# A change to a kernel

A Trainium2 kernel in raw Bass. Each change is traced through the code before it is run; then its result is given, and at the end why.

## The inputs

From the reference program:

~~~python
kernel_name = 'mk_vit_tower_d2_tok_img1024_r4_d8ce14'
~~~

The reference program's inputs, by name, type and shape:

~~~text
x: float32 [16, 3, 96, 96]
L0_tok_W_lin: float32 [256, 768]
L0_tok_b_lin: float32 [256]
L0_tok_class_token: float32 [1, 1, 256]
L0_tok_position_embeddings: float32 [1, 37, 256]
L0_attn_w_q: float32 [256, 1024]
L0_attn_w_k: float32 [256, 1024]
L0_attn_w_v: float32 [256, 1024]
L0_attn_w_o: float32 [1024, 256]
L0_attn_rel_bias_table: float32 [32, 16]
L0_ffn_router_w: float32 [7, 256]
L0_ffn_w_gate: float32 [7, 256, 1024]
L0_ffn_w_up: float32 [7, 256, 1024]
L0_ffn_w_down: float32 [7, 1024, 256]
L0_ffn_sw_gate: float32 [1, 256, 1024]
L0_ffn_sw_up: float32 [1, 256, 1024]
L0_ffn_sw_down: float32 [1, 1024, 256]
L1_attn_W_delta: float32 [256, 256]
L1_attn_b_delta: float32 [256]
L1_attn_W_value: float32 [256, 256]
L1_attn_b_value: float32 [256]
L1_ffn_W_r: float32 [256, 256]
L1_ffn_W_k: float32 [256, 256]
L1_ffn_W_v: float32 [256, 256]
L1_ffn_mu_r: float32 [256]
L1_ffn_mu_k: float32 [256]
~~~

## The kernel

This version passes the check below. Parts that the changes do not touch are left out, as marked.

~~~python
import math
from contextlib import ExitStack
import numpy as np
import concourse.bass as bass
from concourse import mybir
F32 = mybir.dt.float32
F32R = mybir.dt.float32r
ACT = mybir.ActivationFunctionType
ALU = mybir.AluOpType
AX = mybir.AxisListType
P = 128
B = 16
# ... lines 13 to 15 left out
T = NP + 1
N = B * T
D = 256
KD = D // P
FP = 3 * PATCH * PATCH
KF = FP // P
HEADS = 16
# ... lines 23 to 26 left out
REL = 2 * T - 1
MR = 48
HID = 1024
KH = HID // P
# ... lines 31 to 33 left out
NC = N // C
# ... lines 35 to 50 left out
W1 = KD * HID
# ... lines 52 to 71 left out
def pat(a, off, *dims):
    return bass.AP(a.tensor, a.offset + off, [list(a.ap[0])] + [list(d) for d in dims])
def vit_tower(nc, blocks, par, const, table, w_q, w_k, w_v, w_o, w_gate, w_up, w_down, w_l1, out):
    ctx = ExitStack()
    with ctx:
# ... lines 77 to 80 left out
        ws = sb("w_stage", 3 * W1)
        vreg = sb("v_region", PAIRS * INNER)
        hT = sb("hT", KD * N)
# ... lines 84 to 97 left out
        ones = sb("ones_over_d", P)
        zero = sb("zeros", P)
        blank = sb("blank_rows", 2 * D)
        small = sb("small", 24)
# ... lines 102 to 144 left out
        gh_h, gh_l = cr[:, 0:KH * SLOTS], cr[:, KH * SLOTS:2 * KH * SLOTS]
        G, R = KD * SLOTS, ST * D
        r0 = 2 * KH * SLOTS
        def xg(e):
            o = 2 * KH * SLOTS + (e % 2) * 2 * R
            return cr[:, o:o + G], cr[:, o + R:o + R + G]
        yw = 2 * KH * SLOTS + (E % 2) * 2 * R
# ... lines 152 to 158 left out
        XW = B * (T + 1)
# ... lines 160 to 175 left out
        L1AT = (HID // 2, HID + HID // 2, W1 + HID // 2, W1 + HID + HID // 2)
        def last_w(i, k, m):
            o = (L1AT[i] if i < 4 else 2 * W1 + KH // 2 * D) + k * D + m * P
            return ws[:, o:o + P]
        tmp = [vreg[:, o:o + KD * N] for o in [L1W + k * KD * N for k in range(4)] + [0, KD * N]]
# ... lines 181 to 184 left out
        bias_t = ptb[0:HEADS, 0:REL]
# ... lines 186 to 190 left out
        def route_bank(t):
            return 7 if t < TA else 6
        count_i = ctx.enter_context(nc.sbuf_tensor("count_i", [P, 1], mybir.dt.int32))
# ... lines 194 to 200 stand in the diff
            "d_zero d_rows d_x1 d_x2 xt_mm xt_ok sel_set pos_mm count_set rows_set acc_ok "
            "g_mm g_silu g_mul g_hi g_lo xg_mm g_xh g_xl g_y y_ok r_scaled mixed spread_mm hot_ok slot_ok yw_hi yw_lo merged "
            "b_mm b_silu b_mul b_hi b_lo b_dn "
            "rt_mm rt_shift rt_exp dve_chain comb_set cb_mm cb_ev "
            "up_lo dn0_hi dn0_lo gu_mm silu_ok gate_mul "
# ... lines 206 to 214 left out
        PARTS = HALVES + ("dn",)
        d_e = {n: sem(f"d_{n}") for n in PARTS}
        hi_e = {n: sem(f"hi_{n}") for n in PARTS}
        lo_e = {n: sem(f"lo_{n}") for n in PARTS}
# ... lines 219 to 230 left out
        def piece(a, n, rows=KH):
            if n == "dn":
                return a[:, 2 * W1:2 * W1 + rows * D]
            return pat(a[:], (n[0] == "u") * W1 + int(n[1]) * (HID // 2), [HID, KD], [1, HID // 2])
        def tokens(t):
            return min(P, N - t * P)
        def columns(a, p, h):
            return pat(a[:], p * W1 + h * (INNER // 2), [INNER, KD], [1, INNER // 2])
        def unit(u):
            return (u // KH, u % KH) if u < KH else (1, u - KH + KH * C - FRONT if u < FRONT else u - FRONT)
# ... lines 241 to 256 left out
        def mean_bank(L, c):
            if L == 2:
                return bank(4 + 2 * c, NC)
            if (L, c) == (0, 1):
                return bank(7, NC)
            return bank(6, NC, P) if L == 1 and c == 1 else bank(2 * c, NC)
# ... lines 263 to 267 left out
        def rows_of(a, c, m):
            return a[:, m * N + c * NC:m * N + (c + 1) * NC]
        block = ctx.enter_context(nc.Block())
        @block.sync
        def _(sp):
# ... lines 273 to 281 left out
            def gather_tokens(g, *pieces):
                at = 0
                for o, n in pieces:
                    sp.dma_start(pat(xv, 2 * KD * P * (g - 3) + at, [P, 2 * KD], [1, n]).bitcast(F32),
                                 pat(xs[:], o, [NT, 2 * KD], [1, n]).bitcast(F32)).then_inc(s["d_xv"], 16)
                    at += n
            def part(p):
                return ws[:, p * W1:(p + 1) * W1]
            def rows(w, k):
                return w.rearrange("(k p) n -> p k n", p=P)
            sp.dma_start(part(2).rearrange("p (k n) -> p k n", k=KD), rows(w_v, KD)).then_inc(d_w[2], 16)
            sp.dma_start(part(1).rearrange("p (k n) -> p k n", k=KD), rows(w_k, KD)).then_inc(d_w[1], 16)
            sp.dma_start(part(0).rearrange("p (k n) -> p k n", k=KD), rows(w_q, KD)).then_inc(d_w[0], 16)
# ... lines 295 to 302 stand in the diff
                             bass.AP(brows.tensor, brows.offset + T - 1, [[REL - 1, MR], [MR * REL, HEADS], [1, T]])
                             ).then_inc(s["d_bias"], 16)
            sp.wait_ge(w_lo[2], 1)
            sp.wait_ge(s["up_lo"], 1)
# ... lines 307 to 319 left out
            move(0, 1, 0, evicted_rows(0, T, MR))
            evicted(1)
            move(0, 2, VR - MR, evicted_rows(1, T2 - MR, MR))
# ... lines 323 to 325 left out
            sp.wait_ge(s["gap_set"], 4)
            evicted(2)
            move(1, 4, VR - MR, evicted_rows(2, T2 - MR, MR))
            move_torn(2, 0)
            evicted(3)
            move(0, 1, T2, evicted_rows(3, 0, MR))
            move(0, 2, 0, evicted_rows(3, T, MR))
            move(1, 4, 0, evicted_rows(3, T2, MR))
# ... lines 334 to 336 left out
            move(1, 6, VR - MR, evicted_rows(4, T2 - MR, MR))
            def load(n, e, rows=KH):
                x = e % NX
                if n == "dn":
                    sp.dma_start(piece(ws, n, rows).rearrange("p (k n) -> p k n", k=rows),
                                 w_down[x].rearrange("(k p) n -> p k n", p=P)[:, 0:rows, :]).then_inc(d_e[n], 16)
                else:
                    w, j = (w_gate if n[0] == "g" else w_up), int(n[1])
                    sp.dma_start(piece(ws, n),
                                 w[x].rearrange("(k p) n -> p k n", p=P)[:, :, j * (HID // 2):(j + 1) * (HID // 2)]
                                 ).then_inc(d_e[n], 16)
            def fill_rows(i):
# ... lines 349 to 354 stand in the diff
            sp.wait_ge(s["const_set"], 4)
            fill_rows(0)
            sp.wait_ge(w_lo[0], 1)
            sp.wait_ge(s["up_lo"], 3)
# ... lines 359 to 369 left out
            sp.wait_ge(s["sc_ev"], 10)
            fill_rows(3)
            sp.wait_ge(s["sc_ev"], 11)
            load("u1", 0)
# ... lines 374 to 387 stand in the diff
                         slot_rows(xrows, 1, E - 1)).then_inc(s["d_x2"], 16)
            for n in HALVES:
                reload(n, 2)
            for e in range(2, E):
                reload("dn", e)
                for n in HALVES:
                    reload(n, e + 1)
            reload("dn", E)
            reload("g0", NX)
            reload("u0", NX)
            sp.wait_ge(lo_e["g1"], NX)
            sp.wait_ge(lo_e["u1"], NX)
            sp.dma_start(pat(ws[:], L1AT[0], [HID, 4], [1, KD * D]),
                         w_l1[:, 0:4 * KD * D].rearrange("p (i n) -> p i n", i=4)).then_inc(s["d_l1"], 16)
            reload("dn", NX, KH // 2)
            sp.dma_start(ws[:, 2 * W1 + KH // 2 * D:2 * W1 + KH // 2 * D + KD * D],
                         w_l1[:, 4 * KD * D:L1W]).then_inc(s["d_l1"], 16)
            def send(m0, m1, c):
                sp.dma_start(out.rearrange("(m p) n -> p m n", p=P)[:, m0:m1, c * NC:(c + 1) * NC],
                             chunk(tmp[5], c)[:, m0:m1, :]).then_inc(s["d_out"], 16)
# ... lines 408 to 415 left out
        def _(pool):
            g = nc.gpsimd
            g.memset(zero[:], 0.0).then_inc(s["const_set"], 1)
            g.memset(ones[:], 1.0 / D).then_inc(s["const_set"], 1)
            g.memset(eps[:], EPS).then_inc(s["const_set"], 1)
            for a in (xnf, xh, xl):
                g.memset(pat(a[:], N, [NT, KD], [1, NT - N]).bitcast(F32), 0.0).then_inc(s["pad_set"], 1)
            g.memset(bias[0:QR, :], 0.0).then_inc(s["gap_set"], 1)
            g.memset(sreg[0:QR, 0:3 * SC], 0.0).then_inc(s["gap_set"], 1)
            g.memset(blank[0:SP, :], 0.0).then_inc(s["const_set"], 1)
            for pair in (PPC + 1, PPC + 2):
                g.memset(v_all[0:VR, pair * INNER:(pair + 1) * INNER], 0.0).then_inc(s["gap_set"], 1)
            def half_low(n, e):
                pool.wait_ge(hi_e[n], e + 1)
                for k in range(KD):
                    o = W1 + k * HID + int(n[1]) * (HID // 2)
                    r = slice(o, o + HID // 2)
                    w = g.tensor_tensor(wl[:, r], ws[:, r], wh[:, r].bitcast(F32), ALU.subtract)
                w.then_inc(lo_e[n], 1)
            def down_low(e, rows=KH):
                pool.wait_ge(hi_e["dn"], e + 1)
                for k in range(0, rows, 2):
                    r = slice(2 * W1 + k * D, 2 * W1 + (k + 2) * D)
                    w = g.tensor_tensor(wl[:, r], ws[:, r], wh[:, r].bitcast(F32), ALU.subtract)
                w.then_inc(lo_e["dn"], 1)
            for p in (2, 1, 0):
# ... lines 442 to 445 left out
                for k in range(KD):
                    o = p * W1 + k * INNER + h * (INNER // 2)
# ... lines 448 to 450 left out
            for t in range(2 * HP + 1):
# ... lines 452 to 456 left out
                if t >= 1:
# ... lines 458 to 460 left out
                    g.tensor_tensor(sc, sc, pat(stat[0:QR, :], (u % 3) * 24 + 16, [1, 8], [0, T]),
                                    ALU.mult).then_inc(s["normed"], 1)
# ... lines 463 to 470 left out
            for k in range(KD):
                if k == 1:
                    pool.wait_ge(s["gate_mul"], 1)
                r = slice(W1 + k * HID + HID // 2, W1 + (k + 1) * HID)
                w = g.tensor_tensor(wl[:, r], ws[:, r], wh[:, r].bitcast(F32), ALU.subtract)
            w.then_inc(lo_e["u1"], 1)
# ... lines 477 to 505 left out
            with pool.Else():
                def dense_expert(e):
                    def weigh(u):
                        pool.wait_ge(s["gate_mul"], e * 16 + (u + 1 - BACK))
                        pool.wait_ge(s["hid_lo"], e * 16 + (u - 1 - BACK))
                        g.tensor_tensor(wprod_b[:, (u % 2) * NC:(u % 2 + 1) * NC],
                                        prod_b[:, (u % 2) * NC:(u % 2 + 1) * NC],
                                        cbe[:, (u // 8) * NC:(u // 8 + 1) * NC], ALU.mult).then_inc(s["weighted"], 1)
# ... lines 514 to 537 left out
                g.memset(small[:, 16:17], 0.0).then_inc(s["xg_mm"], E - 1)
                half_low("u0", NX)
                down_low(NX, KH // 2)
            for c in range(C):
                for m in range(KD):
                    pool.wait_ge(s["ln_xn"], 8 + 2 * c + m)
                    g.tensor_scalar(pat(tmp[4], m * N + c * NC, [T, BC], [1, T]),
                                    pat(xnf[:], m * XW + c * BC * (T + 1), [T + 1, BC], [1, T]),
                                    small[:, 4 + m:5 + m], None, ALU.mult).then_inc(s["mixr_mul"], 1)
            for i, (m, c) in enumerate(MC[:3]):
                r = slice(m * N + c * NC, m * N + (c + 1) * NC)
                pool.wait_ge(s["gated"], i + 1)
                g.tensor_tensor(tmp[5][:, r], hT[:, r], tmp[2][:, r], ALU.add).then_inc(s["out0_ok"], 1)
        @block.scalar
        def _(act):
# ... lines 553 to 556 left out
            def output_high(i):
                r = slice(2 * W1 + i * W1 // 4, 2 * W1 + (i + 1) * W1 // 4)
                act.wait_ge(d_w[2], 32)
                a.activation(wh[:, r], ws[:, r], ACT.Copy).then_inc(w_hi[2], 1)
            def columns_high(p, h):
                act.wait_ge(d_w[p], 16)
                a.activation(columns(wh, p, h), columns(ws, p, h), ACT.Copy).then_inc(w_hi[p], 1)
            for k in range(FULL, KF):
                act.wait_ge(d_patch[k], 16)
                a.activation(wh[:, k * D:(k + 1) * D], wlin_s(k), ACT.Copy).then_inc(s["tok_hi"], 1)
                a.activation(patch_h[:, patch_at(k, 0)], patch_s(k, 0), ACT.Copy).then_inc(s["tok_hi"], 1)
            for k in range(FULL, KF):
                act.wait_ge(d_late[k // (KF // C)], 16)
                a.activation(patch_h[:, patch_at(k, 1)], patch_s(k, 1), ACT.Copy).then_inc(s["tok_hi"], 1)
            def preload(func, j):
                a.activation(small[:, 8 + j:9 + j], eps[:, 0:1], func)
            def square(L, c):
                if (L, c) in FINE:
                    for m in range(KD):
                        act.wait_ge(s["ln_xc"], centred(L, c) + m + 1)
                        a.activation(rows_of(sq, c, m), rows_of(xc, c, m), ACT.Square).then_inc(s["ln_sq"], 1)
                else:
                    act.wait_ge(s["ln_xc"], centred(L, c) + 1)
                    a.activation(chunk(sq[:], c), chunk(xc[:], c), ACT.Square).then_inc(s["ln_sq"], 1)
# ... lines 581 to 592 left out
            act.wait_ge(s["const_set"], 3)
            act.wait_ge(s["pad_set"], 3)
            square(0, 0)
# ... lines 596 to 600 left out
            act.wait_ge(s["tok_mm"], 4)
# ... lines 602 to 604 left out
            square(0, 1)
# ... lines 606 to 626 left out
            for t in range(2 * HP + 2):
# ... lines 628 to 645 left out
                if t >= 2:
                    act.wait_ge(s["ctx_mm"], v + 1)
                    hp, c = v // 2, v % 2
                    a.activation(context_of(ctx_h, hp, c), context_banks(), ACT.Copy).then_inc(s["ctx_hi"], 1)
# ... lines 650 to 656 stand in the diff
                act.wait_ge(d_e["dn"], 32)
                a.activation(wh[:, h], ws[:, h], ACT.Copy).then_inc(done, 1)
            for n in ("g0", "u0", "u1", "g1"):
                piece_high(n, 0)
            square(1, 0)
# ... lines 662 to 666 left out
            def silu(e, u):
                done = 0 if isinstance(e, int) and e == 0 else e * 16 - BACK
                act.wait_ge(s["gu_mm"], done + (u + 1))
                if not (isinstance(e, int) and e == 0 and u < 2):
                    act.wait_ge(s["gate_mul"], done + (u - 1))
                a.activation(silu_b[:, (u % 2) * NC:(u % 2 + 1) * NC], bank(2 * (u % 2), NC),
                             ACT.Silu).then_inc(s["silu_ok"], 1)
            def shared_high(u):
                act.wait_ge(s["gate_mul"], u + 1)
# ... lines 676 to 683 left out
            for u in range(FRONT):
                silu(0, u)
                if u == 0:
                    shared_high(0)
                    square(1, 1)
# ... lines 689 to 694 left out
                if u == 2:
                    high(1, 1)
                    shared_down_high(1, hi_e["dn"])
# ... lines 698 to 714 left out
            piece_high("dn", 1)
# ... lines 716 to 747 left out
            with act.If(act.value_load(count_i[0:1, 0:1]) <= HELD):
# ... lines 749 to 806 left out
                square(2, 0)
                back_high(3)
            with act.Else():
                def all_high(e):
                    act.wait_ge(s["gate_mul"], e * 16 - BACK)
# ... lines 812 to 814 left out
                    piece_high("dn", e)
# ... lines 816 to 820 left out
                act.wait_ge(s["gate_mul"], NX * 16 - BACK)
# ... lines 822 to 824 left out
                piece_high("dn", NX, KH // 2)
                back()
                square(2, 0)
            def sigmoid_tables():
                a.preload_act_table_set("sigmoid_and_others")
            def delta(c, m):
# ... lines 831 to 833 left out
                a.activation(tmp[0][:, r], bank(4 + i, NC), ACT.Sigmoid,
                             bias=pb[:, PB_BD + m:PB_BD + m + 1]).then_inc(s["ra_sig"], 1)
                act.wait_ge(s["ra_sig"], 2 * i + 1)
                a.activation(tmp[2][:, r], tmp[0][:, r], ACT.Copy, scale=-1.0, bias=1.0).then_inc(s["ra_sig"], 1)
            def previous(c, m):
                act.wait_ge(s["ln_xn"], 8 + 2 * c + m)
                a.activation(pat(tmp[1], m * N + c * NC, [T, BC], [1, T]),
                             pat(xnf[:], m * XW + c * BC * (T + 1), [T + 1, BC], [1, T]),
                             ACT.Copy, scale=small[:, 6 + m:7 + m]).then_inc(s["mix_mul"], 1)
            def relu_first(c):
                act.wait_ge(s["rk_mm"], 4 * c + 2)
                a.activation(chunk(tmp[1], c), pat(bank(2 * c), 0, [512, KD], [1, NC]),
                             ACT.Relu).then_inc(s["k_relu"], 1)
            def receptance(c):
                for m in range(KD):
                    i = KD * c + m
                    act.wait_ge(s["rk_mm"], 4 * c + 3 + m)
                    a.activation(tmp[0][:, m * N + c * NC:m * N + (c + 1) * NC], bank(4 + i, NC),
# ... lines 852 to 856 left out
            square(2, 1)
            log_exp_tables()
            root(2, 1)
            sigmoid_tables()
# ... lines 861 to 868 stand in the diff
            previous(0, 1)
            root(3, 1)
            previous(1, 0)
            previous(1, 1)
# ... lines 873 to 878 left out
        def _(dve):
            v = nc.vector
            chain = [0]
            def link(ins):
                chain[0] += 1
                ins.then_inc(s["dve_chain"], 1)
                dve.wait_ge(s["dve_chain"], chain[0])
            def sub(o, x, hi):
                return v.tensor_tensor(o, x, hi.bitcast(F32), ALU.subtract)
            def columns_low(p, h, ready):
                dve.wait_ge(w_hi[p], ready)
                sub(columns(wl, p, h), columns(ws, p, h), columns(wh, p, h)).then_inc(w_lo[p], 1)
            def patch_low(k, c, split):
                dve.wait_ge(s["tok_hi"], split)
                sub(patch_l[:, patch_at(k, c)], patch_s(k, c), patch_h[:, patch_at(k, c)]).then_inc(s["tok_lo"], 1)
            SPLIT0 = 2 * (KF - FULL)
            for k in range(FULL, KF):
                r = slice(k * D, (k + 1) * D)
                dve.wait_ge(s["tok_hi"], 2 * (k - FULL) + 1)
                sub(wl[:, r], wlin_s(k), wh[:, r]).then_inc(s["tok_lo"], 1)
                patch_low(k, 0, 2 * (k - FULL) + 2)
            dve.wait_ge(s["d_par"], 16)
# ... lines 901 to 907 stand in the diff
                v.scalar_tensor_tensor(out=pat(hT[:], m * N + c * NC + 1, [T, BC], [1, NP]),
                                       in0=bank(4 + i, NPC).rearrange("p (b n) -> p b n", b=BC),
                                       scalar=pb[:, PB_BLIN + m:PB_BLIN + m + 1],
                                       in1=pat(pb[:], PB_POS + m * T + 1, [0, BC], [1, NP]),
                                       op0=ALU.add, op1=ALU.add).then_inc(s["h_ready"], 1)
            def centre(L, c):
                dve.wait_ge(s["ln_mean"], 2 * L + c + 1)
                if (L, c) in FINE:
                    for m in range(KD):
                        v.tensor_tensor(rows_of(xc, c, m), rows_of(hT, c, m), mean_bank(L, c),
                                        ALU.subtract).then_inc(s["ln_xc"], 1)
                else:
                    v.tensor_tensor(chunk(xc[:], c), chunk(hT[:], c), pat(mean_bank(L, c), 0, [0, KD], [1, NC]),
                                    ALU.subtract).then_inc(s["ln_xc"], 1)
            def normal(L, c):
                dve.wait_ge(s["ln_rs"], 2 * L + c + 1)
                if (L, c) in FINE:
                    for m in range(KD):
                        v.tensor_tensor(xnf[:, m * NT + c * NC:m * NT + (c + 1) * NC], rows_of(xc, c, m),
                                        rstd[:, c * NC:(c + 1) * NC], ALU.mult).then_inc(s["ln_xn"], 1)
                else:
                    v.tensor_tensor(chunk(xnf[:], c, NT), chunk(xc[:], c), pat(rstd[:], c * NC, [0, KD], [1, NC]),
                                    ALU.mult).then_inc(s["ln_xn"], 1)
# ... lines 931 to 944 left out
            dve.wait_ge(s["bias_mm"], 1)
            v.tensor_copy(bias_t, bank(5, REL)[0:HEADS, :]).then_inc(s["bias_ev"], 1)
# ... lines 947 to 954 left out
            normal(0, 1)
            v_evac(1)
            low(0, 1)
# ... lines 958 to 964 stand in the diff
                    hp = t // 2
                    dve.wait_ge(s["sc_mm"], t + 1)
                    if t >= 3:
                        dve.wait_ge(s["pt_mm"], t - 2)
                    v.tensor_tensor(pat(sreg[0:QR, :], (t % 3) * SC, [4 * T2, 2], [T2, 4], [1, T]),
                                    pat(ps[0:QR, 0, :], 0, [512, 2], [T, 4], [1, T]),
                                    pat(bias[0:QR, :], 2 * hp * T, [T, 2], [0, 4], [1, T]),
                                    ALU.add).then_inc(s["sc_ev"], 1)
# ... lines 973 to 980 left out
                if 1 <= t <= 2 * HP:
# ... lines 982 to 984 left out
                    v.tensor_reduce(sm, tiles8(u), AX.X, ALU.add).then_inc(s["summed"], 1)
# ... lines 986 to 992 left out
            def piece_low(n, e):
                dve.wait_ge(hi_e[n], e + 1)
                sub(piece(wl, n), piece(ws, n), piece(wh, n)).then_inc(lo_e[n], 1)
            def add_attention(i):
# ... lines 997 to 999 left out
                v.tensor_tensor(hT[:, r], hT[:, r], bank(6 - 2 * c + m, NC), ALU.add).then_inc(s["h_ready"], 1)
            def shared_down_low(i, ready, done):
                h = slice(2 * W1 + i * W1 // 2, 2 * W1 + (i + 1) * W1 // 2)
                dve.wait_ge(ready, 1)
                sub(wl[:, h], ws[:, h], wh[:, h]).then_inc(done, 1)
# ... lines 1005 to 1025 left out
            def rank_experts(t0, t1):
# ... lines 1027 to 1037 left out
                v.tensor_tensor(pat(sel, t0 * 8, [8, n], [1, E]), pat(selm, t0 * E, [E, n], [1, E]),
                                pat(rcb, RB_REAL + t0, [1, n], [0, E]), ALU.mult).then_inc(s["sel_set"], 1)
# ... lines 1040 to 1043 left out
            def token_weights():
# ... lines 1045 to 1049 left out
                v.tensor_tensor(pat(comb, 0, [8, TT], [1, E]), pat(ex, 0, [E, TT], [1, E]),
                                pat(sm5, 0, [1, TT], [0, E]), ALU.mult).then_inc(s["comb_set"], 1)
# ... lines 1052 to 1087 left out
            def add_shared(i, done):
                m, c = MC[i]
                r = slice(m * N + c * NC, m * N + (c + 1) * NC)
                v.tensor_tensor(hT[:, r], hT[:, r], bank(4 + i, NC), ALU.add).then_inc(done, 1)
# ... lines 1092 to 1094 left out
            for u in range(FRONT):
# ... lines 1096 to 1100 left out
                v.tensor_tensor(prod_b[:, r], silu_b[:, r], bank(2 * (u % 2) + 1, NC),
                                ALU.mult).then_inc(s["gate_mul"], 1)
# ... lines 1103 to 1126 left out
                if u == 10:
                    dve.wait_ge(s["dn_mm"], KH)
# ... lines 1129 to 1137 left out
            def back_mul(i):
# ... lines 1139 to 1143 left out
                v.tensor_tensor(prod_k[:, r], silu_k[:, r], bank(2 * (i % 2) + 1, NC), ALU.mult).then_inc(s["b_mul"], 1)
# ... lines 1145 to 1148 left out
            def weigh(t):
# ... lines 1150 to 1152 left out
                v.scalar_tensor_tensor(out=back0[0:n, o:o + D], in0=back0[0:n, o:o + D],
                                       scalar=tok_w[0:n, t:t + 1], in1=back1[0:n, o:o + D],
                                       op0=ALU.mult, op1=ALU.add).then_inc(s["mixed"], 1)
# ... lines 1156 to 1162 left out
            def dense_expert(e):
                for u in range(16):
# ... lines 1165 to 1167 left out
                    v.tensor_tensor(prod_b[:, r], silu_b[:, r], bank(2 * (u % 2) + 1, NC),
                                    ALU.mult).then_inc(s["gate_mul"], 1)
            link(v.tensor_scalar(small[:, 4:8], pb[:, PB_MUR:PB_MUR + 4], -1.0, 1.0, ALU.mult, ALU.add))
            linked = chain[0]
            with dve.If(dve.value_load(count_i[0:1, 0:1]) <= HELD):
# ... lines 1173 to 1188 left out
                def gathered_expert(e):
                    x, final = e - 1, e == E
                    def gate(i):
                        dve.wait_ge(s["g_silu"], x * 4 + (i + 1))
                        v.tensor_tensor(pat(prod_g, (i % 2) * G, [SLOTS, 2], [1, SLOTS]),
                                        pat(silu_g, (i % 2) * G, [SLOTS, 2], [1, SLOTS]),
                                        pat(bank(2 * (i % 2)), SLOTS, [512, 2], [1, SLOTS]),
                                        ALU.mult).then_inc(s["g_mul"], 1)
# ... lines 1197 to 1217 left out
                    if final:
                        v.tensor_reduce(slot_w, pat(sq[:], 0, [N, ST], [1, N]), AX.X, ALU.add).then_inc(s["slot_ok"], 1)
# ... lines 1220 to 1224 left out
                    if final:
# ... lines 1226 to 1235 left out
                        dve.wait_ge(hi_e["dn"], NX + 1)
                        sub(piece(wl, "dn", KH // 2), piece(ws, "dn", KH // 2),
                            piece(wh, "dn", KH // 2)).then_inc(lo_e["dn"], 1)
# ... lines 1239 to 1249 left out
                def add_merged(m, c):
                    r = slice(m * N + c * NC, m * N + (c + 1) * NC)
                    v.tensor_tensor(hT[:, r], hT[:, r], bank(4 + 2 * c + m, NC), ALU.add).then_inc(s["h_ready"], 1)
# ... lines 1253 to 1271 left out
            with dve.Else():
# ... lines 1273 to 1286 left out
                with dve.Fori(2, NX) as e:
                    for n in ("g0", "g1"):
                        piece_low(n, e)
                    dve.wait_ge(hi_e["dn"], e + 1)
                    sub(piece(wl, "dn"), piece(ws, "dn"), piece(wh, "dn")).then_inc(lo_e["dn"], 1)
# ... lines 1292 to 1294 left out
                add_shared(0, s["h_ready"])
                add_shared(1, s["h_ready"])
# ... lines 1297 to 1300 left out
                add_shared(2, s["h_ready"])
                add_shared(3, s["h_ready"])
            def mark(ins):
                chain[0] += 1
                ins.then_inc(s["dve_chain"], 1)
                return chain[0]
            def inject(c, m):
                i = KD * c + m
                r = slice(m * N + c * NC, m * N + (c + 1) * NC)
                dve.wait_ge(s["ra_sig"], 2 * i + 2)
                v.memset(pat(tmp[2], m * N + c * NC, [T, BC]), 0.0)
                dve.wait_ge(s["ra_mm"], 2 * i + 2)
                return mark(v.scalar_tensor_tensor(out=tmp[1][:, r], in0=bank(i, NC),
                                                   scalar=pb[:, PB_BV + m:PB_BV + m + 1],
                                                   in1=tmp[0][:, r], op0=ALU.add, op1=ALU.mult))
            def state(c, m, injected):
# ... lines 1317 to 1322 stand in the diff
                v.tensor_tensor(hT[:, r], hT[:, r], tmp[3][:, r], ALU.add).then_inc(s["h_ready"], 1)
            def normal_spread(c):
                dve.wait_ge(s["ln_rs"], 7 + c)
                for m in range(KD):
                    v.tensor_tensor(pat(xnf[:], m * XW + c * BC * (T + 1) + 1, [T + 1, BC], [1, T]),
                                    pat(xc[:], m * N + c * NC, [T, BC], [1, T]),
                                    pat(rstd[:], c * NC, [T, BC], [1, T]), ALU.mult).then_inc(s["ln_xn"], 1)
            def mix(c, k, m):
# ... lines 1331 to 1333 left out
                v.scalar_tensor_tensor(out=pat(tmp[2 + k], m * N + c * NC, [T, BC], [1, T]),
                                       in0=pat(xnf[:], m * XW + c * BC * (T + 1) + 1, [T + 1, BC], [1, T]),
                                       scalar=pb[:, PB_MUR + j:PB_MUR + j + 1],
                                       in1=pat(tmp[(4, 1)[k]], m * N + c * NC, [T, BC], [1, T]),
                                       op0=ALU.mult, op1=ALU.add).then_inc(s["mix_ok"], 1)
            def relu_square(c):
                dve.wait_ge(s["k_relu"], c + 1)
                dve.wait_ge(s["mix_ok"], 4 * c + 4)
                v.tensor_tensor(chunk(tmp[4], c), chunk(tmp[1], c), chunk(tmp[1], c), ALU.mult).then_inc(s["k_sq"], 1)
# ... lines 1343 to 1351 stand in the diff
            v.memset(pat(xnf[:], 0, [T + 1, KD * B]), 0.0)
            add_state(1, 1, scan11)
            normal_spread(0)
            centre(3, 1)
# ... lines 1356 to 1366 left out
            for i, (m, c) in enumerate(MC):
# ... lines 1368 to 1370 left out
                w = v.tensor_tensor(tmp[2][:, r], tmp[0][:, r], bank(i, NC), ALU.mult)
                if i < 3:
                    w.then_inc(s["gated"], 1)
                else:
                    link(w)
                    v.tensor_tensor(tmp[5][:, r], hT[:, r], tmp[2][:, r], ALU.add).then_inc(s["out_ok"], 1)
        @block.tensor
        def _(pe):
            mm = nc.tensor.matmul
            def three(o, a_h, a_l, b_h, b_l, start, stop):
                mm(o, a_h, b_h, start=start, stop=False)
                mm(o, a_h, b_l, start=False, stop=False)
                return mm(o, a_l, b_h, start=False, stop=stop)
            def keep_clock(n, b=3):
                for _ in range(n):
                    mm(bank(b, P), zero[:], zero[:], start=True, stop=True)
            pe.wait_ge(s["const_set"], 1)
            keep_clock(9)
            def mean(L, c):
                for k in range(KD):
                    pe.wait_ge(s["h_ready"], 4 * L + 2 * c + (k + 1 if (L, c) in FINE else KD))
# ... lines 1392 to 1397 stand in the diff
                    w = mm(var_bank(L, c), ones[:], sq[:, k * N + c * NC:k * N + (c + 1) * NC],
                           start=(k == 0), stop=(k == KD - 1))
                w.then_inc(s["ln_var"], 1)
            def embed(k, c):
                for m in range(KD):
                    o = bank(4 + KD * c + m, NPC)
                    if k < FULL:
                        mm(o, wlin_s(k)[:, m * P:(m + 1) * P], patch_s(k, c), start=(k == 0), stop=False)
                    else:
# ... lines 1407 to 1409 left out
                        if k == KF - 1:
                            w.then_inc(s["tok_mm"], 1)
            for k in range(KF):
                if k < FULL:
                    pe.wait_ge(d_patch[k], 16)
                else:
                    pe.wait_ge(s["tok_lo"], 2 * (k - FULL) + 2)
                embed(k, 0)
# ... lines 1418 to 1424 stand in the diff
                pe.wait_ge(s["tok_lo"], 2 * (KF - FULL) + k - FULL + 1)
                embed(k, 1)
                if k == FULL:
                    variance(0, 0)
                    pe.wait_ge(s["d_bias_in"], 32)
                    mm(ps[0:HEADS, 5, 0:REL], tb[0:BUCKETS, :], cb[0:BUCKETS, CB_OH:CB_OH + REL],
                       start=True, stop=True).then_inc(s["bias_mm"], 1)
            def value_full(g, n):
                for k in range(KD):
                    o = k * NT + V_FIRST[g] * T
                    w = mm(ps[0:V_ROWS[g], v_bank(g, n), :], xnf[:, o:o + V_ROWS[g]],
                           ws[:, 2 * W1 + k * INNER + n * 512:2 * W1 + k * INNER + (n + 1) * 512],
                           start=(k == 0), stop=(k == KD - 1))
                w.then_inc(s["v_mm"], 1)
            def value(g, n):
                if g >= 2:
                    pe.wait_ge(s["v_ev_act"] if n == 0 else s["v_ev_dve"], g)
                for k in range(KD):
                    x_h, x_l = v_tokens(g, k)
                    w_ = slice(2 * W1 + k * INNER + n * 512, 2 * W1 + k * INNER + (n + 1) * 512)
# ... lines 1445 to 1449 left out
            mean(0, 1)
# ... lines 1451 to 1457 left out
            pe.wait_ge(s["bias_ev"], 1)
            pe.wait_ge(s["d_const"], 16)
            def project(hp, c, j):
# ... lines 1461 to 1465 left out
                for k in range(KD):
                    w_ = slice(j * W1 + k * INNER + hp * P, j * W1 + k * INNER + (hp + 1) * P)
# ... lines 1468 to 1477 left out
            def output(m, c, k0, k1):
                for k in range(k0, k1):
                    w_ = slice(2 * W1 + k * D + m * P, 2 * W1 + k * D + (m + 1) * P)
# ... lines 1481 to 1487 left out
            for t in range(2 * HP + 2):
# ... lines 1489 to 1516 left out
                if t + 2 < 2 * HP:
# ... lines 1518 to 1522 left out
                    if t == 0:
                        for g in (2, 3):
                            if g == 3:
                                pe.wait_ge(s["d_xv"], 80)
# ... lines 1527 to 1560 left out
            def gate_up(e, u):
                shared = isinstance(e, int) and e == 0
                c, j = unit(u) if shared else (u // KH, u % KH)
                if not (shared and u < 2):
                    pe.wait_ge(s["gate_mul"], u - 1 if shared else e * 16 + (u - 1 - BACK))
# ... lines 1566 to 1606 left out
            def turn_rows(e):
                if e == 1:
                    pe.wait_ge(s["d_x1"], 16)
                    pe.wait_ge(s["gate_mul"], FRONT - 1)
# ... lines 1611 to 1618 left out
            def half_ready(j, e):
                pe.wait_ge(lo_e[f"g{j}"], e + 1)
                pe.wait_ge(lo_e[f"u{j}"], e + 1)
# ... lines 1622 to 1630 left out
            for u in range(2, FRONT):
# ... lines 1632 to 1643 left out
                if u == 6:
                    pe.wait_ge(lo_e["dn"], 1)
# ... lines 1646 to 1655 left out
            def back_gate_up(i):
                if i >= 2:
                    pe.wait_ge(s["b_mul"], i - 1)
                for q in range(2):
                    for k in range(KD):
                        w_ = slice(q * W1 + k * HID + i * P, q * W1 + k * HID + (i + 1) * P)
# ... lines 1662 to 1665 left out
            def back_down(j):
                if j == 0:
                    pe.wait_ge(lo_e["dn"], NX + 1)
                pe.wait_ge(s["b_lo"], j + 1)
                for m in range(KD):
                    w_ = slice(2 * W1 + j * D + m * P, 2 * W1 + j * D + (m + 1) * P)
# ... lines 1672 to 1682 left out
            def dense_expert(e):
# ... lines 1684 to 1687 left out
                for u in range(2, 16):
                    gate_up(e, u)
                    if u == 2:
                        pe.wait_ge(lo_e["dn"], e + 1)
# ... lines 1692 to 1694 left out
            def full(o, w_i, m, x, o0, width, ready=None):
                for k in range(KD):
                    if ready:
                        pe.wait_ge(s["ln_xn"], ready + k)
                    w = mm(o, last_w(w_i, k, m), x[:, k * width + o0:k * width + o0 + NC],
# ... lines 1700 to 1711 left out
            def values(c):
                pe.wait_ge(s["k_sq"], c + 1)
                for m in range(KD):
                    full(bank(KD * c + m, NC), 4, m, tmp[4], c * NC, N).then_inc(s["vv_mm"], 1)
            def last_layer():
                pe.wait_ge(s["b_mul"], BACK)
                pe.wait_ge(s["d_l1"], 32)
                gate(0, 0, 0)
                mean(2, 1)
                gate(0, 1, 0)
# ... lines 1722 to 1731 stand in the diff
                keep_clock(8, 1)
                variance(3, 1)
                project(0, 3, tmp[3], 3)
                project(0, 2, tmp[2], 4)
                project(1, 3, tmp[3], 6)
                values(0)
                project(1, 2, tmp[2], 8)
                values(1)
            pe.wait_ge(s["count_set"], 1)
            with pe.If(pe.value_load(count_i[0:1, 0:1]) <= HELD):
# ... lines 1742 to 1747 left out
                def merge(c, between=lambda: None):
                    pe.wait_ge(s["yw_lo"], ST)
                    pe.wait_ge(s["mixed"], TT if c else 3)
                    for m in range(KD):
# ... lines 1752 to 1754 left out
                        for st in range(ST):
                            y_ = slice(st * D + m * P, st * D + (m + 1) * P)
                            mm(bank(o, NC), yw_h[0:SP, y_], hot(st, c)[0:SP, :], start=(c == 0 and st == 0), stop=False)
                            mm(bank(o, NC), yw_l[0:SP, y_], hot(st, c)[0:SP, :], start=False, stop=False)
                        t, k0, k1, at = PART[c]
                        mm(bank(o, k1 - k0, at), back0[:, t * D + m * P:t * D + (m + 1) * P], ident[:, k0:k1],
                           start=False, stop=False)
                    for m in range(KD):
                        for i, (t, at) in enumerate(WHOLE[c]):
                            n = tokens(t)
                            w = mm(bank(4 + 2 * c + m, n, at), back0[0:n, t * D + m * P:t * D + (m + 1) * P],
                                   ident[0:n, 0:n], start=False, stop=(c == 0 and i == 1), is_transpose=True)
                    w.then_inc(s["merged"], 1)
                def gathered_expert(e):
                    x = e - 1
                    x_h, x_l = xg(e)
                    def gate_up(i):
                        if e == 1 and i == 0:
                            pe.wait_ge(s["gate_mul"], FRONT)
                        if x * 4 + i >= 2:
                            pe.wait_ge(s["g_mul"], x * 4 + i - 1)
                        for jj in range(2):
                            j = 2 * i + jj
                            for q in range(2):
                                for k in range(KD):
                                    w_ = slice(q * W1 + k * HID + j * P, q * W1 + k * HID + (j + 1) * P)
# ... lines 1781 to 1784 left out
                    def down(i):
                        pe.wait_ge(s["g_lo"], x * 4 + (i + 1))
                        for j in (2 * i, 2 * i + 1):
                            w_ = slice(2 * W1 + j * D, 2 * W1 + (j + 1) * D)
# ... lines 1789 to 1813 left out
                    pe.wait_ge(lo_e["dn"], e + 1)
# ... lines 1815 to 1839 left out
            with pe.Else():
                pe.wait_ge(s["gate_mul"], FRONT)
# ... lines 1842 to 1856 left out
                for i in range(KD):
                    mm(bank(4 + i, P), zero[:], ident, start=False, stop=True).then_inc(s["moe_mm"], 1)
                half_ready(0, NX)
                pe.wait_ge(s["gate_mul"], NX * 16 - BACK)
# ... lines 1861 to 1920 left out
~~~

## The check

Each version is built for the chip and then run in the instruction-level simulator with its race detector on. The run must end, and the outputs must be finite and agree with the reference within bounds. A version can fail by a data race, a semaphore race, a deadlock, NaN or inf, wrong values, a read of memory that it has not written, or a refusal by the build. The simulator fills memory that was never written with NaN and refuses most reads of bytes that still belong to an earlier tile.

## Change 1, to the kernel above

~~~diff
--- before.py
+++ after.py
@@ -194,7 +194,7 @@
         row_i = ctx.enter_context(nc.sbuf_tensor("row_i", [P, 2 * TT], mybir.dt.uint32))
         s = {n: sem(n) for n in (
             "d_par d_bias_in d_const d_l1 d_out "
-            "const_set pad_set gap_set d_xv bias_mm bias_ev d_brows d_bias tok_hi tok_lo tok_mm cls_set h_ready "
+            "const_set pad_set gap_set d_xv bias_mm bias_ev scanned d_bias tok_hi tok_lo tok_mm old_mean h_ready "
             "ln_mean ln_xc ln_sq ln_var ln_log ln_rs ln_xn ln_hi ln_lo "
             "v_mm v_ev_act v_ev_dve q_mm k_mm q_ev k_ev sc_mm sc_ev maxed shifted expd summed recip normed "
             "pt_mm pt_ev ctx_mm ctx_hi ctx_lo wo_mm "
@@ -295,8 +295,8 @@
             sp.dma_start(cb[:, CB_ID:CB], const[:, CB_ID:CB]).then_inc(s["d_const"], 16)
             sp.wait_ge(s["bias_ev"], 1)
             sp.dma_start(brows.rearrange("h (q r) -> h q r", r=REL),
-                         pat(bias_t, 0, [0, MR], [1, REL])).then_inc(s["d_brows"], 16)
-            sp.wait_ge(s["d_brows"], 16)
+                         pat(bias_t, 0, [0, MR], [1, REL])).then_inc(s["d_bias"], 16)
+            sp.wait_ge(s["d_bias"], 16)
             sp.wait_ge(s["gap_set"], 1)
             for b2 in range(2):
                 sp.dma_start(bias[b2 * RT:b2 * RT + MR, :].rearrange("q (h k) -> q h k", k=T),
@@ -349,6 +349,10 @@
                 sp.dma_start(xrows[i * FILL:(i + 1) * FILL, :].rearrange("(p r) n -> p (r n)", p=SP)
                              .rearrange("p (a b) -> p a b", b=2 * D),
                              pat(blank[0:SP, :], 0, [0, FILL // SP // 2], [1, 2 * D])).then_inc(s["d_zero"], 16)
+            def load_down_half(e, i):
+                sp.dma_start(ws[:, 2 * W1 + i * W1 // 2:2 * W1 + (i + 1) * W1 // 2].rearrange("p (k n) -> p k n", k=KH // 2),
+                             w_down[e].rearrange("(k p) n -> p k n", p=P)[:, i * KH // 2:(i + 1) * KH // 2, :]
+                             ).then_inc(d_e["dn"], 16)
             def reload(n, e, rows=KH):
                 sp.wait_ge(lo_e[n], e)
                 load(n, e, rows)
@@ -374,14 +378,15 @@
             sp.wait_ge(w_lo[2], 2)
             for i in range(2):
                 sp.wait_ge(s["sc_ev"], 12 + 2 * i)
-                sp.dma_start(ws[:, 2 * W1 + i * W1 // 2:2 * W1 + (i + 1) * W1 // 2].rearrange("p (k n) -> p k n", k=KH // 2),
-                             w_down[0].rearrange("(k p) n -> p k n", p=P)[:, i * KH // 2:(i + 1) * KH // 2, :]
-                             ).then_inc(d_e["dn"], 16)
+                load_down_half(0, i)
             sp.wait_ge(s["sc_ev"], 15)
             sp.dma_start(slot_rows(yrows, E - 1, 2), pat(blank[0:SP, :], 0, [0, ST], [1, 2 * D])).then_inc(s["d_zero"], 16)
             for n in HALVES:
                 reload(n, 1)
-            reload("dn", 1)
+            sp.wait_ge(lo_e["dn"], 1)
+            for i in range(2):
+                sp.wait_ge(s["gate_mul"], 7 + 2 * i)
+                load_down_half(1, i)
             sp.wait_ge(s["d_rows"], 16 * 2 * TT)
             sp.dma_start(pat(x_rows[0:SP, :], 0, [D, ST], [1, D]), slot_rows(xrows, 0)).then_inc(s["d_x1"], 16)
             sp.dma_start(pat(x_rows[0:SP, :], R, [(E - 1) * D, ST], [1, (E - 1) * D]),
@@ -650,7 +655,7 @@
                 if 3 <= t < 7:
                     output_high(t - 3)
             def piece_high(n, e, rows=KH):
-                act.wait_ge(d_e[n], e * 16 + (32 if n == "dn" else 16))
+                act.wait_ge(d_e[n], e * 16 + (48 if n == "dn" else 16))
                 a.activation(piece(wh, n, rows), piece(ws, n, rows), ACT.Copy).then_inc(hi_e[n], 1)
             def shared_down_high(i, done):
                 h = slice(2 * W1 + i * W1 // 2, 2 * W1 + (i + 1) * W1 // 2)
@@ -861,8 +866,8 @@
             delta(0, 1)
             delta(1, 0)
             delta(1, 1)
+            square(3, 0)
             log_exp_tables()
-            square(3, 0)
             root(3, 0)
             previous(0, 0)
             square(3, 1)
@@ -901,7 +906,7 @@
             link(v.tensor_tensor(small[:, 0:KD], pb[:, PB_CLS:PB_CLS + KD],
                                  pat(pb[:], PB_POS, [T, KD]), ALU.add))
             v.tensor_copy(pat(hT[:], 0, [N, KD], [T, B]),
-                          pat(small[:], 0, [1, KD], [0, B])).then_inc(s["cls_set"], 1)
+                          pat(small[:], 0, [1, KD], [0, B]))
             def embedded(i):
                 m, c = MC[i]
                 dve.wait_ge(s["tok_mm"], i + 1)
@@ -958,7 +963,7 @@
             dve.wait_ge(s["d_const"], 16)
             v.memset(sel, 0.0).then_inc(s["sel_set"], 1)
             dve.wait_ge(s["sel_set"], 1)
-            dve.wait_ge(s["d_bias"], 32)
+            dve.wait_ge(s["d_bias"], 48)
             dve.wait_ge(s["gap_set"], 2)
             for t in range(2 * HP + 3):
                 if t < 2 * HP:
@@ -1317,6 +1322,14 @@
                 r = slice(m * N + c * NC, m * N + (c + 1) * NC)
                 dve.wait_ge(s["dve_chain"], injected)
                 return mark(v.tensor_tensor_scan(tmp[3][:, r], tmp[2][:, r], tmp[1][:, r], 0.0, ALU.mult, ALU.add))
+            def last_state(injected):
+                r = slice(N, N + NC)
+                dve.wait_ge(s["dve_chain"], injected)
+                v.tensor_tensor_scan(tmp[3][:, r], tmp[2][:, r], tmp[1][:, r], 0.0, ALU.mult, ALU.add
+                                     ).then_inc(s["scanned"], 1)
+                dve.wait_ge(s["scanned"], 1)
+                dve.wait_ge(s["old_mean"], 1)
+                v.tensor_tensor(hT[:, r], hT[:, r], tmp[3][:, r], ALU.add).then_inc(s["h_ready"], 1)
             def add_state(c, m, scanned):
                 r = slice(m * N + c * NC, m * N + (c + 1) * NC)
                 dve.wait_ge(s["dve_chain"], scanned)
@@ -1343,9 +1356,10 @@
             centre(2, 1)
             add_state(0, 0, state(0, 0, inject(0, 0)))
             normal(2, 1)
-            add_state(0, 1, state(0, 1, inject(0, 1)))
-            scan10 = state(1, 0, inject(1, 0))
+            last_state(inject(0, 1))
+            in10 = inject(1, 0)
             centre(3, 0)
+            scan10 = state(1, 0, in10)
             in11 = inject(1, 1)
             add_state(1, 0, scan10)
             scan11 = state(1, 1, in11)
@@ -1392,6 +1406,13 @@
                     w = mm(mean_bank(L, c), ones[:], hT[:, k * N + c * NC:k * N + (c + 1) * NC],
                            start=(k == 0), stop=(k == KD - 1))
                 w.then_inc(s["ln_mean"], 1)
+            def old_mean():
+                pe.wait_ge(s["h_ready"], 13)
+                mm(mean_bank(3, 0), ones[:], rows_of(hT, 0, 0), start=True, stop=False)
+                mm(mean_bank(3, 0), ones[:], rows_of(hT, 0, 1), start=False, stop=False).then_inc(s["old_mean"], 1)
+            def state_mean():
+                pe.wait_ge(s["scanned"], 1)
+                mm(mean_bank(3, 0), ones[:], rows_of(tmp[3], 0, 1), start=False, stop=True).then_inc(s["ln_mean"], 1)
             def variance(L, c):
                 for k in range(KD):
                     pe.wait_ge(s["ln_sq"], centred(L, c) + (k if (L, c) in FINE else 0) + 1)
@@ -1418,7 +1439,6 @@
             pe.wait_ge(d_late[0], 16)
             embed(0, 1)
             pe.wait_ge(s["const_set"], 3)
-            pe.wait_ge(s["cls_set"], 1)
             mean(0, 0)
             embed(1, 1)
             for k in range(FULL, KF):
@@ -1722,10 +1742,11 @@
                 variance(2, 1)
                 gate(0, 0, 1)
                 gate(0, 1, 1)
+                old_mean()
                 gate(1, 0, 0)
                 gate(1, 1, 0)
                 gate(1, 0, 1)
-                mean(3, 0)
+                state_mean()
                 gate(1, 1, 1)
                 variance(3, 0)
                 mean(3, 1)
~~~

### Trace

1. The hunks in order.
- Names: `d_brows` and `cls_set` go. `scanned` and `old_mean` come in.
- SP bias: the `brows` write now increments `d_bias`, and SP waits for 16.
- `load_down_half(e, i)` is added: half of ws "dn", half of `w_down[e]`, `d_e["dn"]` +16.
- Expert 0 uses the helper. Expert 1 replaces `reload("dn", 1)` with two halves behind `gate_mul` 7 and 9.
- `piece_high`: the constant for "dn" goes from 32 to 48.
- ACT: `square(3, 0)` moves before `log_exp_tables()`.
- DVE: the class-token copy loses its increment. The `d_bias` wait goes from 32 to 48.
- DVE: `last_state` is added. `inject(1, 0)`, `centre(3, 0)` and `state(1, 0, ...)` are reordered.
- PE: `old_mean` and `state_mean` are added on `mean_bank(3, 0)`. The `cls_set` wait goes. `mean(3, 0)` is replaced by the pair.

2. `d_bias`. The write of `brows` adds 16, and SP waits for 16 before issuing the two `b2` loads, so only that DMA can meet the wait. The two loads bring the total to 32 and 48, and DVE waits for 48. The full count means that all the data landed. Closed.

3. `d_e["dn"]`. Expert 0 gives 32, expert 1 gives 64, expert 2 gives 80, and each later one adds 16. `piece_high("dn", e)` waits for `e * 16 + 48`: 64 for e=1, 80 for e=2, and 48+16·NX for the last. The shared part waits for 32. Can an expert 1 increment meet that wait early? No: SP first waits `lo_e["dn"]` 1, which follows `hi_e["dn"]`, which follows the wait for 32.

4. Geometry of the halves. W1 = KD·HID = 2048 = KH·D. A half is 1024 columns, 4 rows of 256, matching `[:, i*4:(i+1)*4, :]`. Both halves tile the "dn" area. The old bytes are free once the low split of expert 0 is done. `shared_down_low` handles halves in turn on DVE, and `lo_e["dn"]` 1 is the completion of the subtraction.

5. Can `gate_mul` 7 or 9 deadlock SP? DVE increments it in its FRONT loop, which contains `u == 10`, so FRONT is at least 11 and the count passes 9. The half loads of expert 1 are issued before these waits, and the printed `piece_high("dn", 1)` comes after ACT's FRONT loop. The first products need only expert 0 data. No cycle appears.

6. `cls_set`. The copy writes column 0 of each hT image. `mean(0, 0)` waits for `h_ready`, incremented by the later `embedded` instructions on the same engine. The Trainium skill page on PSUM gives VectorE's queue as strict FIFO, and an engine-attached increment fires on completion, so a later completion covers the copy. The passing code relies on this for PE too: only the last of several instructions carries the increment. Closed.

7. `square(3, 0)` before the table load. Square is a cheap function that the ScalarE page names among the one-ULP functions, and it says that cheap functions fill every set. That it comes after `delta(1, 1)` is unchanged. It waits for `ln_xc`, so it needs `centre(3, 0)`, examined below.

8. Bank and accumulation of the new mean. `mean_bank(3, 0)` is `bank(2 * c, NC)`, bank 0. The last printed reader of bank 0 is `inject(0, 0)`, with `in0=bank(0)`. `old_mean` waits for `h_ready` 13; twelve come from layers 0 to 2, and the 13th is `add_state(0, 0)`, behind that read. Its group opens with `start=True`. Gates with c=1 have results in banks 2, 3, 6 and 7, as read by `inject` and `delta`, so they leave bank 0's bits alone. `state_mean` adds with `start=False, stop=True`. The sum is the new m=0 rows, the old m=1 rows and the scan rows for m=1, c=0: columns N to N+NC in each, equal to the new mean.

9. Is there a cycle around `old_mean`? PE stalls until `h_ready` 13. DVE needs `ra_sig` 2 and `ra_mm` 2, from gates before it and `delta(0, 0)`. ACT needs `variance(2, 0)` first, also before it on PE. DVE then needs `old_mean` 1, reachable once `add_state(0, 0)` finishes. `state_mean` needs `scanned` 1. No cycle.

10. hT rows m=1, c=0: PE reads against the DVE write. The second matmul of `old_mean` increments `old_mean`, and `last_state` waits for it before its add. The read before the write is ordered. The scan result is ordered for both readers by `scanned` 1: DVE waits for it before the add, PE before the matmul. The later overwrite of `tmp[3]` by `mix` follows `ln_mean` 7, after `state_mean`. Closed.

11. `centre(3, 0)` reads hT for c=0, both m. Who orders it after the add into m=1? The writer is `v.tensor_tensor(hT[:, r], hT[:, r], tmp[3][:, r], ALU.add).then_inc(s["h_ready"], 1)`, value 14. Before the change, `mean(3, 0)` waited for `h_ready` 14, and `centre` waited for `ln_mean` 7, so the add was complete. Now the seventh increment comes from `state_mean`, which waits for `s["scanned"]`, 1. That increment belongs to the scan, the instruction before the add.

12. Does another wait supply the order? After the add DVE runs `inject(1, 0)`: wait `ra_sig` 6, memset, wait `ra_mm` 6, scalar_tensor_tensor with a mark. The two waits are met by ACT's `delta(1, 0)` and PE's `gate(1, 0, 0)` and `gate(1, 1, 0)`, which use xnf from `normal(2, 1)`, issued before `last_state`. The mark would prove the add complete by FIFO, but `dve.wait_ge(s["dve_chain"], injected)` for in10 stands in `state(1, 0, in10)`, after `centre(3, 0)`. The bodies of `gate` and the first lines of `delta` are left out; nothing printed ties them to `h_ready` 14.

13. Is queue order enough? The Vector page says that the DRAIN does not make a same-engine read after write safe, and that a semaphore is needed; it also records that one intervening DVE op removed the staleness in its measurement. Two ops stand between here, so stale values on silicon are unlikely. That is an observation about bytes, not an ordering edge. The kernel waits on such pairs throughout: `link(...)` before the class copy, and `scanned` inside `last_state`. A detector that needs completion waits sees a write and a read of hT[:, N:N+NC] unordered.

14. The chain counts otherwise hold. `last_state` adds none, in10 follows inject(0,1), and scan10, in11 and scan11 follow in turn. Each wait uses the value returned by its own mark.

15. Weighing. The counts, halves, accumulation and WAR edges close. The one open place is the read of hT m=1, c=0 by `centre(3, 0)` after the add of `last_state`, where the `h_ready` 14 edge was lost. The values would most likely be right, so the forecast is a reported data race on SBUF. The doubt is whether intervening DVE instructions satisfy the detector, or an unprinted wait supplies the edge.

Verdict before the run: it fails with a data race (chance of passing: 33 in 100).

### Result

The version failed with a data race.

~~~text
RaceCondition: Single-core race (core 0)
READ(hT) without proper synchronization with prior op WRITE(hT) which is DVE instruction #335, but this READ is only synchronized with DVE instructions through #334.
Prior Instruction I-2698 : DVE TensorTensor wait:S[old_mean]>=1 out=[dt.float32@hT_set+592:[[1184, 128], [1, 296]]] in=[dt.float32@hT_set+592:[[1184, 128], [1, 296]], dt.float32@v_region_set+6704:[[8192, 128], [1, 296]]] op=AluOpType.add  update:S[h_ready]++1
Current Instruction I-2705 : DVE TensorTensor out=[dt.float32@x_centred_set+592:[[1184, 128], [1, 296]]] in=[dt.float32@hT_set+592:[[1184, 128], [1, 296]], dt.float32@ps_set:[[4096, 128], [1, 296]]] op=AluOpType.subtract  update:S[ln_xc]++1
~~~

## Trying a fix

Step 11 found this fault. I-2698 is the add in `last_state`, DVE instruction #335, raising `h_ready` to 14; I-2705 is the m=1 subtract of `centre(3, 0)`, ordered only through #334, the scan behind `scanned`. The repair has to restore `h_ready` 14.

~~~diff
--- before.py
+++ after.py
@@ -1359,4 +1359,5 @@
             last_state(inject(0, 1))
             in10 = inject(1, 0)
+            dve.wait_ge(s["h_ready"], 14)
             centre(3, 0)
             scan10 = state(1, 0, in10)
~~~

Layers 0 to 2 give twelve increments, `add_state(0, 0)` the 13th and `last_state` the 14th, so the wait covers the add before `centre(3, 0)` reads it. The next increment, in `add_state(1, 0)`, comes later on the same engine, so neither a deadlock nor a count race arises. The split mean and the new order stay. The remaining risk is a later fault that the first report hid, in lines left out. Chance of passing: 88 in 100.

The patched version passed the check.

The run confirms that the wait for `h_ready` 14 orders the add before the centre's read; the patched version was not run on a chip. The patch cures the fault and keeps the split mean and the reordering. The m=0 subtract is held for the add too, though it reads only rows that `add_state(0, 0)` finished. A wait at the same place for the mark of `in10` would cover the add as well, as step 12 notes, so the repair did not have to use `h_ready`.

## Why change 1 failed

The deciding rule is that on VectorE a same-engine read after a write needs a wait that covers the write's completion, directly or through another engine, or an explicit drain between them. It comes from the check's report, and the Trainium skill's VectorE page says that the DRAIN does not make a same-engine read after a write safe. Before the change, `mean(3, 0)` on PE carried that completion on to `centre(3, 0)` through `ln_mean`. The page also measured that one intervening DVE op removes the stale read, and three intervene here, so only the checker is likely to object.

The trace in hindsight. Steps 11 and 12 decided it. Step 13 counts two ops between the write and the read, but the read reported is the m=1 subtract alone, so the m=0 subtract stands between as well. The first run settles step 15's doubt: intervening DVE instructions do not satisfy the detector, and no unprinted wait supplied the edge. The patched version's pass bears that out. Step 5 is false in "The half loads of expert 1 are issued before these waits": in the code `sp.wait_ge(s["gate_mul"], 7 + 2 * i)` precedes each `load_down_half(1, i)`. Its no-cycle finding still stands on the FRONT loop running past u = 10. Step 12 rested partly on the left-out body of `gate` and first lines of `delta`. Step 7 inferred that Square is in every set. Step 8's "columns N to N+NC in each" holds only for the two m=1 operands; the m=0 rows are columns 0 to NC.

To carry over. When a change lets a semaphore fire before a write that it used to follow, as this split mean does, check every consumer that used that semaphore as proof of the write, including one on the writer's own engine.
